# A change to a kernel

A Trainium2 kernel in raw Bass. Each change is traced through the code before it is run; then its result is given, and at the end why.

## The inputs

From the reference program:

~~~python
kernel_name = 'mk_recurrent_d2_jaxref_r4_41cfc6'
~~~

The reference program's inputs, by name, type and shape:

~~~text
L0_attn_x: float32 [4, 1024, 256]
L0_attn_qkv_w: float32 [256, 768]
L0_attn_qkv_b: float32 [768]
L0_attn_proj_w: float32 [256, 256]
L0_attn_proj_b: float32 [256]
L0_attn_rel_bias: float32 [127, 16]
L0_ffn_w_router: float32 [256, 32]
L0_ffn_w_gate: float32 [32, 256, 256]
L0_ffn_w_up: float32 [32, 256, 256]
L0_ffn_w_down: float32 [32, 256, 256]
L1_attn_Wq: float32 [256, 256]
L1_attn_bq: float32 [256]
L1_attn_Wk: float32 [256, 256]
L1_attn_bk: float32 [256]
L1_attn_Wv: float32 [256, 256]
L1_attn_bv: float32 [256]
L1_ffn_Wg: float32 [256, 8]
L1_ffn_bg: float32 [8]
L1_ffn_W1: float32 [8, 256, 1024]
L1_ffn_b1: float32 [8, 1024]
L1_ffn_W2: float32 [8, 1024, 256]
L1_ffn_b2: float32 [8, 256]
~~~

## The kernel

This version passes the check below. Parts that the changes do not touch are left out, as marked.

~~~python
import numpy as np
import concourse.bass as bass
from concourse import mybir
F32 = mybir.dt.float32
I32 = mybir.dt.int32
ALU = mybir.AluOpType
ACT = mybir.ActivationFunctionType
AX = mybir.AxisListType
P = 128
BATCH, SEQ, D = 4, 1024, 256
T = BATCH * SEQ
NT = T // P
KD = D // P
LN_EPS = 1e-5
HEADS, WIN = 16, 64
HD = D // HEADS
PAIRS = HEADS // 2
E0, F0 = 32, 256
CAP = -(-5 * T // (4 * E0))
SLOTS0 = E0 * CAP
E1, F1, TOPK = 8, 1024, 2
TILES1 = (T * TOPK + E1 * (P - 1)) // P
SLOTS1 = TILES1 * P
UNIT_EPS, TOPK_EPS = 1e-8, 1e-8
CONST_COLS = {}
def constants():
    p = np.arange(P)
    parts = [
# ... lines 29 to 33 left out
        ("iota0", np.tile(np.arange(E0), (P, 1))),
        ("iota0_low", np.tile(np.arange(E0) - E0, (P, 1))),
        ("iota1_low", np.tile(np.arange(E1) - E1, (P, 1))),
        ("tile_start", np.tile(np.arange(TILES1) * P, (P, 1))),
# ... lines 38 to 53 left out
CONSTS = constants()
class Mark:
    def __init__(self, stage):
        self.stage, self.awaited, self.count = stage, False, 0
def named(marks):
    if isinstance(marks, Mark):
        return [marks]
    return [x for m in marks or () for x in named(m)]
class Queue:
    def __init__(self, name):
        self.name, self.steps = name, []
    def add(self, stage, issue, after, dma=False):
        waits = named(after)
        for m in waits:
            m.awaited = True
        mark = Mark(f"{self.name}_{stage}")
        self.steps.append((issue, waits, mark, dma))
        return mark
    def count(self):
        values = {}
        for _, _, mark, dma in self.steps:
            if dma or mark.awaited:
                values[mark.stage] = values.get(mark.stage, 0) + (16 if dma else 1)
                mark.count = values[mark.stage]
        return values
    def emit(self, engine, sems):
        seen = {}
        for issue, waits, mark, dma in self.steps:
# ... lines 82 to 93 left out
def build(nc, a, out, stop_at=None):
    pe, dve, act, pool, sp = Queue("pe"), Queue("dve"), Queue("act"), Queue("pool"), Queue("sp")
    def mm(stage, o, lhsT, rhs, start, stop, after=()):
        return pe.add(stage, lambda e: e.matmul(o, lhsT, rhs, start=start, stop=stop), after)
    def turn(stage, o, i, ident, after=()):
        return pe.add(stage, lambda e: e.transpose(o, i, ident), after)
    def activate(stage, o, i, func, after=(), bias=0.0, scale=1.0):
        if func == ACT.Copy:
            return act.add(stage, lambda e: e.activation(o, i, func), after)
        return act.add(stage, lambda e: e.activation(o, i, func, bias=bias, scale=scale), after)
    def tt(stage, o, i0, i1, op, after=(), on=dve):
        return on.add(stage, lambda e: e.tensor_tensor(o, i0, i1, op), after)
    def ts(stage, o, i, s1, s2, op0, op1=None, after=(), on=dve):
        if op1 is None:
            return on.add(stage, lambda e: e.tensor_scalar(o, i, s1, None, op0), after)
        return on.add(stage, lambda e: e.tensor_scalar(o, i, s1, s2, op0, op1), after)
    def stt(stage, o, i0, s, i1, op0, op1, after=()):
        return dve.add(stage, lambda e: e.scalar_tensor_tensor(out=o, in0=i0, scalar=s, in1=i1, op0=op0, op1=op1),
                       after)
    def reduce(stage, o, i, op, after=()):
        return dve.add(stage, lambda e: e.tensor_reduce(o, i, AX.X, op), after)
    def copy(stage, o, i, after=(), on=dve):
        return on.add(stage, lambda e: e.tensor_copy(o, i), after)
    def recip(stage, o, i, after=()):
        return dve.add(stage, lambda e: e.reciprocal(o, i), after)
    def fill(stage, o, value, after=(), on=dve):
        return on.add(stage, lambda e: e.memset(o, value), after)
    def dma(stage, o, i, after=(), on=sp):
        return on.add(stage, lambda e: e.dma_start(o, i), after, dma=True)
    top = [16512]
    def place(name, shape, dtype=F32):
        size = 4
        for n in shape[1:]:
            size *= n
        t = nc.alloc_sbuf_tensor_at(name, list(shape), dtype, offset=top[0])
        top[0] += -(-size // 32) * 32
        assert top[0] <= 229344, (name, top[0])
        return t
    PS = nc.alloc_psum_tensor("PS", [P, 8, 512], F32)
    bank_busy = [[] for _ in range(8)]
    def dram(name, shape):
        return nc.dram_tensor(name, shape, F32, kind="Internal").ap()
    table0, result0 = dram("table0", (SLOTS0, D)), dram("result0", (SLOTS0, D))
    table1, result1 = dram("table1", (SLOTS1, D)), dram("result1", (SLOTS1, D))
    x1_dram, s1_dram = dram("x1_dram", (T, D)), dram("s1_dram", (T, D))
    const = place("const", [P, CONSTS[0].shape[1]])
    C = {n: const[:, lo:hi] for n, (lo, hi) in CONST_COLS.items()}
    const_in = dma("const", const[:, :], a["const"])
    ident = C["ident"]
    gate_eff = place("gate_eff", [P, NT])
    slot_put = place("slot_put", [P, NT], I32)
# ... lines 145 to 152 left out
    X = place("X", [P, NT, D])
    xn_base = top[0]
    XN = place("XN", [P, NT, D])
    after_xn = top[0]
    XT = place("XT", [P, NT // 2, KD, 2 * P])
    after_xt = top[0]
    s_base = top[0]
    S = place("S", [P, NT, D])
# ... lines 161 to 167 left out
        for lo in range(0, width, 8 * D):
# ... lines 169 to 173 left out
    def layernorm(g, ready):
        for t in range(g, g + 8):
            s = dve.add("ln_stat", lambda e, t=t: e.bn_stats(stats[:, t, :], X[:, t, :]), ready(t))
            m = dve.add("ln_aggr", lambda e, t=t: e.bn_aggr(mean_var[:, t, :], stats[:, t, :]), [s])
        r = ts("ln_var", rstd[:, g:g + 8], mean_var[:, g:g + 8, 1], LN_EPS, None, ALU.add, after=[m])
        r = activate("ln_sqrt", rstd[:, g:g + 8], rstd[:, g:g + 8], ACT.Sqrt, [r])
        r = recip("ln_rstd", rstd[:, g:g + 8], rstd[:, g:g + 8], [r])
        for t in range(g, g + 8):
            normed[t] = ts("ln_xn", XN[:, t, :], X[:, t, :], mean_var[:, t, 0:1], rstd[:, t:t + 1],
                           ALU.subtract, ALU.mult, [r])
        for t in range(g, g + 8, 2):
            b = (t // 2) % 2
            out_v = PS[:, b, :].rearrange("p (k n) -> p k n", k=KD)
            for k in range(KD):
                for j in range(2):
                    m = turn("ln_turn", out_v[:, k, j * P:(j + 1) * P], XN[:, t + j, k * P:(k + 1) * P], ident,
                             [normed[t + j], const_in, bank_busy[b]])
            turned[t // 2] = activate("ln_xt", XT[:, t // 2, :, :], out_v, ACT.Copy, [m])
            bank_busy[b] = [turned[t // 2]]
    def router_logits(L, router, router_in, n_e, turned, banks):
        per = 512 // n_e
        marks = []
        for i, b in enumerate(banks):
            for t in range(i * per, min((i + 1) * per, NT)):
                for k in range(KD):
                    o = PS[:, b, (t - i * per) * n_e:(t - i * per + 1) * n_e]
                    m = mm("router", o, XT[:, t // 2, k, (t % 2) * P:(t % 2 + 1) * P], router[:, k, :], k == 0, k == KD - 1,
                           [turned[t // 2], router_in, bank_busy[b]])
            marks.append(m)
        return marks
    def over_experts(v, n_e):
        return v.unsqueeze(2).to_broadcast([P, NT, n_e])
    def over_tiles(v, n_e):
        return v.unsqueeze(1).to_broadcast([P, NT, n_e])
    def first_best(scores, best, iota_low, n_e, tmp, hot, first, ready):
        m = tt("route", tmp, scores, over_experts(best, n_e), ALU.is_equal, [ready])
        m = stt("route", tmp, tmp, -float(n_e), over_tiles(iota_low, n_e), ALU.mult, ALU.add, [m])
        m = reduce("route", first, tmp, ALU.min, [m])
        m = ts("route", first, first, float(n_e), None, ALU.add, after=[m])
        return tt("route", hot, over_tiles(iota_low, n_e), over_experts(first, n_e), ALU.is_equal, [m])
# ... lines 214 to 242 left out
    def make_reset(reset, after):
        m = fill("route", reset, 1.0, after)
        return fill("route", reset[:, :, 0:1], 0.0, [m])
    def scatter(stage, table, slots, idx, row, after):
        return pool.add(stage, lambda e: e.indirect_dma_start(
            out=table, out_offset=bass.IndirectOffsetOnAxis(ap=idx, axis=0), in_=row, in_offset=None,
            bounds_check=slots - 1, oob_is_err=False), after, dma=True)
    def gather(stage, table, slots, idx, row, after):
        return pool.add(stage, lambda e: e.indirect_dma_start(
            out=row, out_offset=None, in_=table, in_offset=bass.IndirectOffsetOnAxis(ap=idx, axis=0),
            bounds_check=slots - 1, oob_is_err=False), after, dma=True)
    top[0] = work
    router0 = place("router0", [P, KD, E0])
    qkv_w = place("qkv_w", [P, KD, 3 * D])
    proj_w = place("proj_w", [P, 2, D])
    qkv_b = place("qkv_b", [P, 3 * KD])
    q_bias = place("q_bias", [P, 2, KD])
    v_bias = place("v_bias", [P, D])
    proj_b = place("proj_b", [P, D])
    rel = place("rel", [P, 4, KD, WIN])
    best0 = place("best0", [P, NT])
    first0 = place("first0", [P, NT])
    pos0 = place("pos0", [P, NT])
    taken0 = place("taken0", [P, NT])
    l0_work = top[0]
    router0_in = dma("router0", router0[:, :, :], a["w_router"].rearrange("(k p) e -> p k e", p=P))
    qkv_w_in = dma("qkv_w", qkv_w[:, :, :], a["qkv_w"].rearrange("(k p) n -> p k n", p=P))
    attn_in = [dma("attn_w", proj_w[:, :, :], a["proj_w"]),
               dma("attn_w", qkv_b[:, :], a["qkv_b"]),
               dma("attn_w", v_bias[:, :], a["v_b"].partition_broadcast(P)),
               dma("attn_w", proj_b[:, :], a["proj_b"].partition_broadcast(P)),
               dma("attn_w", rel[:, :, :, :], a["rel"])][-1]
    for g in range(0, NT, 8):
        layernorm(g, lambda t: [x_in[t // 4]])
    normed0, turned0 = list(normed), list(turned)
    top[0] = s_base + 8 * D * 4
    logit0 = place("logit0", [P, NT, E0])
    tmp0 = place("tmp0", [P, NT, E0])
    hot0 = place("hot0", [P, NT, E0])
    totals0 = place("totals0", [P, E0, NT])
    running0 = place("running0", [P, E0, NT])
    reset0 = place("reset0", [P, E0, NT])
    assert top[0] <= work
    routed = {}
    def routing0():
        lg_marks = router_logits(0, router0, router0_in, E0, turned0, [2, 3])
        per = 512 // E0
        reset_ready = make_reset(reset0[:, :, :], [])
        for i in range(2):
            m = copy("route", logit0[:, i * per:(i + 1) * per, :],
                     PS[:, 2 + i, :].rearrange("p (t e) -> p t e", e=E0), [lg_marks[i]])
            bank_busy[2 + i] = [m]
        mb = reduce("route", best0[:, :], logit0[:, :, :], ALU.max, [m])
        yield
        hot_ready = first_best(logit0[:, :, :], best0[:, :], C["iota0_low"], E0, tmp0[:, :, :], hot0[:, :, :],
                               first0[:, :], mb)
        pos_ready = count_before(hot0[:, :, :], E0, hot_ready, [4, 5, 6, 7], reset0[:, :, :], reset_ready,
                                 totals0[:, :, :], running0[:, :, :], tmp0[:, :, :])
        yield
        m = tt("route", tmp0[:, :, :], tmp0[:, :, :], hot0[:, :, :], ALU.mult, [pos_ready])
        m = reduce("route", pos0[:, :], tmp0[:, :, :], ALU.add, [m])
        tk = ts("route", taken0[:, :], pos0[:, :], float(CAP), None, ALU.is_lt, after=[m])
        m = stt("route", pos0[:, :], first0[:, :], float(CAP), pos0[:, :], ALU.mult, ALU.add, [tk])
        m = ts("route", pos0[:, :], pos0[:, :], float(SLOTS0), None, ALU.add, after=[m])
        m = stt("route", pos0[:, :], taken0[:, :], -float(2 * SLOTS0), pos0[:, :], ALU.mult, ALU.add, [m])
        m = ts("route", pos0[:, :], pos0[:, :], float(2 * SLOTS0), None, ALU.add, after=[m])
        put_ready = copy("route", slot_put[:, :], pos0[:, :], [m])
        for t in range(NT):
            routed["scattered"] = scatter("scatter0", table0, SLOTS0, slot_put[:, t:t + 1], XN[:, t, :],
                                          [put_ready, normed0[t], table_zeroed[0]])
        yield
        m = ts("route", pos0[:, :], pos0[:, :], float(SLOTS0 - 1), None, ALU.min, after=[put_ready])
        routed["get"] = copy("route", slot_get[:, :], pos0[:, :], [m])
        m = tt("route", logit0[:, :, :], logit0[:, :, :], over_experts(best0[:, :], E0), ALU.subtract, [hot_ready])
        m = activate("route_exp", logit0[:, :, :], logit0[:, :, :], ACT.Exp, [m])
        yield
        m = reduce("route", gate_eff[:, :], logit0[:, :, :], ALU.add, [m])
        m = recip("route", gate_eff[:, :], gate_eff[:, :], [m])
        routed["gate"] = tt("route", gate_eff[:, :], gate_eff[:, :], taken0[:, :], ALU.mult, [m, tk])
        yield
    UNITS, UW, UT, SR = NT // 2, 4, 2 * P, 3
    top[0] = l0_work
    Q2 = place("Q2", [P, 2, KD, UW, 2, WIN])
    KT = place("KT", [P, 2, KD, UT])
    V = place("V", [P, 2, 2, PAIRS, 2 * HD + 1])
    sc = place("sc", [P, SR, KD, UW, WIN])
    sc_max = place("sc_max", [P, SR, KD, UW])
    prob = place("prob", [P, SR, KD, UW, WIN])
    PT = place("PT", [P, 2, 4, KD, 2, P])
    inv_sum = place("inv_sum", [P, 2, PAIRS])
    O = place("O", [P, UW, PAIRS, HD])
    OT = place("OT", [P, 2, UT])
    y0 = place("y0", [P, 2, 2, D])
    top[0] = persistent_top
    GROUP = 4
    GT = GROUP * CAP // P
    rows0 = place("rows0", [P, 2, D])
    rowsT = place("rowsT", [P, 2, KD, GROUP * CAP])
    wgt0 = place("wgt0", [P, 2, 3, KD, F0])
    silu0 = place("silu0", [P, 2, KD, CAP])
    hT0 = place("hT0", [P, 2, KD, CAP])
    assert top[0] <= xn_base
    qb = None
    for e in range(2):
        qb = ts("q_bias", q_bias[:, e, :], qkv_b[:, 0:KD], C["head_scale"][:, e:e + 1], None, ALU.mult,
                after=[attn_in, const_in])
    v_ones = fill("v_ones", V[:, :, :, :, HD:HD + 1], 1.0, on=pool)
    SCORE_BANKS, MISC, PV_BANKS, GU_BANKS = [0, 1], [2, 3], [6, 7], [4, 5]
    turn_of = {"misc": 0, "gu": 0}
    def next_bank(kind, banks):
        turn_of[kind] += 1
        return banks[turn_of[kind] % 2]
    q_done, k_done, v_done, exp_done, pt_done, s_done = {}, {}, {}, {}, {}, {}
    q2_free, kt_free, v_free, pt_free = [[], []], [[], []], [[], []], [[], []]
    sc_free, prob_free = [[]] * SR, [[]] * SR
    o_free, ot_free, norm_done, ot_done = [], [], {}, {}
    def project_qk(u, which):
        i = u % 2
        b = next_bank("misc", MISC)
        for c in range(KD):
            for k in range(KD):
                col = which * D + c * P
                m = mm("qkv", PS[:, b, c * UT:(c + 1) * UT], qkv_w[:, k, col:col + P], XT[:, u, k, :],
                       k == 0, k == KD - 1, [qkv_w_in, turned0[u], bank_busy[b]])
        for c in range(KD):
            src = PS[:, b, c * UT:(c + 1) * UT]
            if which == 0:
                for e in range(2):
                    m2 = activate("q_out", Q2[:, i, c, :, e, :], src.rearrange("p (w q) -> p w q", w=UW),
                                  ACT.Identity, [m, qb, q2_free[i]], bias=q_bias[:, e, c:c + 1],
                                  scale=C["head_scale"][:, e:e + 1])
            else:
                m2 = activate("k_out", KT[:, i, c, :], src, ACT.Identity, [m, attn_in, kt_free[i]],
                              bias=qkv_b[:, KD + c:KD + c + 1])
        bank_busy[b] = [m2]
        (q_done, k_done)[which][u] = m2
    def project_v(u):
        i = u % 2
        b = next_bank("misc", MISC)
        for j in range(2):
            for k in range(KD):
                m = mm("qkv", PS[:, b, j * D:(j + 1) * D], XT[:, u, k, j * P:(j + 1) * P],
                       qkv_w[:, k, 2 * D:3 * D], k == 0, k == KD - 1, [qkv_w_in, turned0[u], bank_busy[b]])
        for e in range(2):
            src = PS[:, b, :].rearrange("p (j r e h) -> p j r e h", j=2, r=PAIRS, e=2)[:, :, :, e, :]
            vb = v_bias[:, :].rearrange("p (r e h) -> p r e h", r=PAIRS, e=2)[:, :, e, :]
            for j in range(2):
                m2 = tt("v_out", V[:, i, j, :, e * (HD + 1):e * (HD + 1) + HD], src[:, j], vb, ALU.add,
                        [m, attn_in, v_ones, v_free[i]])
        bank_busy[b] = [m2]
        v_done[u] = m2
    def score(s):
        u, g = divmod(s, 4)
        i, b, r = u % 2, SCORE_BANKS[s % 2], s % SR
        for c in range(KD):
            for w in range(UW):
                m = mm("scores", PS[:, b, (c * UW + w) * WIN:(c * UW + w + 1) * WIN],
                       Q2[32 * g:32 * g + 32, i, c, w, :, :].rearrange("p e q -> p (e q)"),
                       KT[32 * g:32 * g + 32, i, c, w * WIN:(w + 1) * WIN], True, True,
                       [q_done[u], k_done[u], bank_busy[b]])
        if g == 3:
            q2_free[i] = [m]
            kt_free[i] = [m]
        for c in range(KD):
            src = PS[:, b, c * UW * WIN:(c + 1) * UW * WIN].rearrange("p (w k) -> p w k", w=UW)
            m2 = tt("sc_bias", sc[:, r, c, :, :], src, rel[:, g, c, :].unsqueeze(1).to_broadcast([P, UW, WIN]),
                    ALU.add, [m, attn_in, sc_free[r]])
        bank_busy[b] = [m2]
        flat = sc[:, r, :, :, :].rearrange("p c w k -> p (c w) k")
        mx = sc_max[:, r, :, :].rearrange("p c w -> p (c w)")
        m = reduce("sc_max", mx, flat, ALU.max, [m2])
        m = tt("sc_sub", flat, flat, mx.unsqueeze(2).to_broadcast([P, KD * UW, WIN]), ALU.subtract, [m])
        exp_done[s] = activate("sc_exp", prob[:, r, :, :, :].rearrange("p c w k -> p (c w k)"),
                               sc[:, r, :, :, :].rearrange("p c w k -> p (c w k)"), ACT.Exp, [m, prob_free[r]])
        sc_free[r] = [exp_done[s]]
    def turn_probabilities(s):
        u, g = divmod(s, 4)
        r, b = s % SR, next_bank("misc", MISC)
        for c in range(KD):
            for wp in range(2):
                m = turn("p_turn", PS[:, b, (c * 2 + wp) * P:(c * 2 + wp + 1) * P],
                         prob[:, r, c, 2 * wp:2 * wp + 2, :].rearrange("p w k -> p (w k)"), ident,
                         [exp_done[s], bank_busy[b]])
        prob_free[r] = [m]
        pt_done[s] = activate("pt_out", PT[:, u % 2, g, :, :, :].rearrange("p c w n -> p (c w n)"), PS[:, b, :],
                              ACT.Copy, [m, pt_free[u % 2]])
        bank_busy[b] = [pt_done[s]]
    def attend(u, wp):
        i = u % 2
        for w2 in range(2):
            for g in range(4):
                for c in range(KD):
                    pair = 4 * c + g
                    m = mm("pv", PS[:, PV_BANKS[w2], pair * (2 * HD + 1):(pair + 1) * (2 * HD + 1)],
                           PT[64 * w2:64 * w2 + 64, i, g, c, wp, :], V[64 * w2:64 * w2 + 64, i, wp, pair, :],
                           True, True, [[pt_done[4 * u + x] for x in range(4)], v_done[u],
                                        [bank_busy[x] for x in PV_BANKS]])
        if wp == 1:
            v_free[i] = [m]
            pt_free[i] = [m]
        av = PS[:, PV_BANKS[0]:PV_BANKS[1] + 1, 0:PAIRS * (2 * HD + 1)].rearrange("p w (r n) -> p w r n", r=PAIRS)
        r = recip("pv_inv", inv_sum[:, :, :], av[:, :, :, HD], [m, norm_done.get("last")])
        for e in range(2):
            rows = slice(64 * e, 64 * e + 64)
            n = tt("pv_norm", O[rows, 2 * wp:2 * wp + 2, :, :],
                   av[rows, :, :, e * (HD + 1):e * (HD + 1) + HD],
                   inv_sum[rows, :, :].unsqueeze(3).to_broadcast([64, 2, PAIRS, HD]), ALU.mult, [r, list(o_free)])
        for x in PV_BANKS:
            bank_busy[x] = [n]
        norm_done["last"] = norm_done[u] = n
    def turn_heads(u):
        b = next_bank("misc", MISC)
        for w in range(UW):
            m = turn("o_turn", PS[:, b, w * P:(w + 1) * P], O[:, w, :, :].rearrange("p r h -> p (r h)"), ident,
                     [norm_done[u], bank_busy[b]])
        o_free[:] = [m]
        m2 = activate("ot_out", OT[:, :, :].rearrange("p e (w q) -> p w e q", w=UW),
                      PS[:, b, :].rearrange("p (w e q) -> p w e q", w=UW, e=2), ACT.Copy, [m, list(ot_free)])
        bank_busy[b] = [m2]
        ot_done[u] = m2
    def project_out(u):
        b = next_bank("misc", MISC)
        for j in range(2):
            for e in range(2):
                m = mm("proj", PS[:, b, j * D:(j + 1) * D], OT[:, e, j * P:(j + 1) * P], proj_w[:, e, :],
                       e == 0, e == 1, [ot_done[u], attn_in, bank_busy[b]])
        ot_free[:] = [m]
        s_done[u] = tt("s_out", S[:, 2 * u:2 * u + 2, :], PS[:, b, :].rearrange("p (j d) -> p j d", j=2),
                       proj_b[:, :].unsqueeze(1).to_broadcast([P, 2, D]), ALU.add,
                       [m, table_zeroed, routed["gate"]])
        bank_busy[b] = [s_done[u]]
# ... lines 474 to 476 left out
    def expert0():
# ... lines 478 to 482 left out
        def load_weights(ex):
            i = ex % 2
            for n, name in enumerate(("w_gate", "w_up", "w_down")):
                m = dma(f"w0_{i}", wgt0[:, i, n, :, :], a[name][ex].rearrange("(k p) n -> p k n", p=P), w_free[i])
            return m
# ... lines 488 to 505 left out
        for ex in range(E0):
# ... lines 507 to 537 left out
            h_free[i] = [m]
            c1 = copy("y0", y0[:, i, 0, :], PS[:, b, 0:D], [m, y_stored[i]])
            c2 = copy("y0", y0[0:tail, i, 1, :], PS[0:tail, b, D:2 * D], [])
            bank_busy[b] = [c2]
            at = ex * CAP
# ... lines 543 to 545 left out
    def advance(generator, n=1):
        for _ in range(n):
            next(generator, None)
    routing, experts = routing0(), expert0()
    advance(routing)
    project_qk(0, 0)
    project_qk(0, 1)
    project_v(0)
    advance(routing, 2)
    score(0)
    score(1)
    for s in range(4 * UNITS):
        u, g = divmod(s, 4)
        if s + 2 < 4 * UNITS and (g >= 2) is False:
            score(s + 2)
        if u + 1 < UNITS and g < 3:
            (lambda: project_qk(u + 1, 0), lambda: project_qk(u + 1, 1), lambda: project_v(u + 1))[g]()
        if u >= 1:
            advance(experts, 2)
            if g < 2:
                attend(u - 1, g)
            elif g == 2:
                turn_heads(u - 1)
            else:
                project_out(u - 1)
        else:
            advance(routing)
        if s + 2 < 4 * UNITS and g >= 2:
            score(s + 2)
        turn_probabilities(s)
# ... lines 576 to 590 left out
    top[0] = persistent_top
# ... lines 592 to 609 left out
    top[0] = work
    NB = D + 1
    RN = E1 + 3
# ... lines 613 to 625 left out
    CH = 2 * P
    z_base = top[0]
    Z = place("Z", [P, 3, 3, 2, CH])
    z_top = top[0]
    SQ = place("SQ", [P, 2, 3, 2, CH])
    MAG = place("MAG", [P, 3, 3, CH])
    pr_base = top[0]
    PR = place("PR", [P, 2, 4, CH])
    RUN = place("RUN", [P, 2, 2, CH])
    U = place("U", [P, 2, 2, CH])
    s1 = place("s1", [P, 2, 2, D])
    attn1_top = top[0]
    top[0] = z_base
# ... lines 639 to 642 left out
    top[0] = pr_base
    got0 = place("got0", [P, 2, 4, D])
    QQ, KK, VV = 0, 1, 2
# ... lines 646 to 654 left out
    for n in range(3):
        for c in range(KD):
            for k in range(KD):
                m = mm("wf", PS[:, c, 0:NB], Wn[:, n, k, c * P:(c + 1) * P], dft[:, k, :], k == 0, k == KD - 1,
                       [wn_in[n], dft_in, bank_busy[c]])
            wf_ready = copy("wf_out", Wf[:, n, c, :], PS[:, c, 0:NB], [m])
            bank_busy[c] = [wf_ready]
        for part in range(2):
            for k in range(KD):
                m = mm("bf", PS[:, 2, 2 * n + part:2 * n + part + 1], dft[:, k, part * P:(part + 1) * P],
                       bn[:, n, k:k + 1], k == 0, k == KD - 1, [bank_busy[2]])
        r = copy("b_rep", b_rep[:, :, :], bn[:, n, :].unsqueeze(2).to_broadcast([P, KD, P]), [dft_in, m])
        for k in range(KD):
            m = mm("bf", PS[:, 2, 8 + n:9 + n], b_rep[:, k, :], dft[:, k, D:NB], k == 0, k == KD - 1, [r])
    copy("bf_out", bf[:, :, :], PS[:, 2, 0:6].rearrange("p (n r) -> p n r", n=3), [m])
    bf_ready = copy("bf_out", nyq_b[:, :], PS[:, 2, 8:11], [m])
    bank_busy[2] = [bf_ready]
    router1_ready = copy("rn_out", router1[:, :, E1:RN].rearrange("p k n -> p n k"), Wf[:, :, :, D], [wf_ready])
    nyq_reset_ready = fill("nyq", nyq_reset[:, :].rearrange("p (b t) -> p b t", b=BATCH)[:, :, 0:1], 0.0,
                           [fill("nyq", nyq_reset[:, :], 1.0, layer0_end)])
    x1_ready, x1_saved = [], []
    got_free = [layer0_end] * 2
    x1_view = x1_dram.rearrange("(t p) d -> p t d", p=P)
    def combine0(q):
        i = q % 2
        for j in range(4):
            t = 4 * q + j
            gm = gather(f"got0_{i}", result0, SLOTS0, slot_get[:, t:t + 1], got0[:, i, j, :],
                        [routed["get"], y_written, got_free[i]])
        for j in range(4):
            t = 4 * q + j
            m = stt("mix0", got0[:, i, j, :], got0[:, i, j, :], gate_eff[:, t:t + 1], XN[:, t, :], ALU.mult, ALU.add,
                    [gm, routed["gate"]])
        m = activate("silu_mix0", got0[:, i, :, :], got0[:, i, :, :], ACT.Silu, [m])
        four = slice(4 * q, 4 * q + 4)
        m = tt("mix0", got0[:, i, :, :], got0[:, i, :, :], S[:, four, :], ALU.mult, [m, s_done[last]])
        m = tt("mix0", X[:, four, :], X[:, four, :], got0[:, i, :, :], ALU.add, [m, x_again[q]])
        got_free[i] = [m]
        x1_saved.append(dma("x1_save", x1_view[:, four, :], X[:, four, :], [m]))
        x1_ready.append(m)
    ROUTER_BANK = 7
    for g in range(0, NT, 8):
# ... lines 697 to 712 left out
    CHUNKS, PER_BATCH = T // CH, SEQ // CH
# ... lines 714 to 733 left out
    def magnitudes(ch):
        root_of[ch] = activate("mag_sqrt", MAG[:, ch % 3, :, :], MAG[:, ch % 3, :, :], ACT.Sqrt, [mag_of[ch]])
# ... lines 736 to 751 left out
        m2 = tt("bind", PR[:, 0, 3, :], z(KK, 1), z(VV, 0), ALU.mult, w)
# ... lines 753 to 755 left out
        for part, (x0, x1, op, mk) in enumerate(((0, 1, ALU.subtract, m1), (2, 3, ALU.add, m2))):
# ... lines 757 to 762 left out
        on = pool if ch in UNBIND_ON_POOL else dve
        w = [qn, runs, pr_free[1]]
        m1 = tt("unbind", PR[:, 1, 0:2, :], RUN[:, i, :, :], Z[:, i3, QQ, :, :], ALU.mult, w, on=on)
        m2 = tt("unbind", PR[:, 1, 2, :], RUN[:, i, 1, :], z(QQ, 0), ALU.mult, w, on=on)
# ... lines 767 to 774 left out
    def inverse(ch):
        i, b = ch % 2, 6 + ch % 2
        for j in range(2):
            for part in range(2):
                m = mm("idft", PS[:, b, j * D:(j + 1) * D], U[:, i, part, j * P:(j + 1) * P], inv[:, part, :],
                       part == 0, part == 1, [bound[ch], bank_busy[b]])
        u_free[i] = [m]
        c = activate("s1_out", s1[:, i, :, :].rearrange("p j d -> p (j d)"), PS[:, b, :], ACT.Copy, [m, s1_free[i]])
        bank_busy[b] = [c]
        s1_free[i] = [dma(f"s1_save{i}", s1_dram[ch * CH:(ch + 1) * CH, :].rearrange("(t p) d -> p t d", p=P),
                          s1[:, i, :, :], [c])]
    UNBIND_ON_POOL = range(11, CHUNKS)
# ... lines 787 to 796 left out
    bank_busy[ROUTER_BANK] = [n]
# ... lines 798 to 815 left out
    bank_busy[7] = [n]
# ... lines 817 to 820 left out
    bank_busy[6] = [n]
# ... lines 822 to 843 left out
    bank_busy[6] = [nyq_ready]
    def routing1_rest():
        m = tt("route", sum1[:, :], best1[:, 0, :], best1[:, 1, :], ALU.add, [hot1_ready])
        m = ts("route", sum1[:, :], sum1[:, :], TOPK_EPS, None, ALU.add, after=[m])
        m = recip("route", sum1[:, :], sum1[:, :], [m])
        for k in range(TOPK):
            w = tt("route", weight1[:, k, :], best1[:, k, :], sum1[:, :], ALU.mult, [m])
        m = tt("route", owner[:, :, :], pad_end[:, :].unsqueeze(1).to_broadcast([P, TILES1, E1]),
               C["tile_start"].unsqueeze(2).to_broadcast([P, TILES1, E1]), ALU.is_le, [slot1_ready])
        m = reduce("route", owner_f[:, :], owner[:, :, :], ALU.add, [m])
        m = ts("route", owner_f[:, :], owner_f[:, :], float(E1 - 1), None, ALU.min, after=[m])
        return w, copy("route", tile_expert[:, :], owner_f[0:1, :], [m])
    top[0] = persistent_top
    W1 = place("W1", [P, E1, KD, F1])
    assert top[0] == after_xn
    KF = F1 // P
# ... lines 860 to 862 left out
    SCATTERS = 6
    def load_w1(ex, after):
        return dma("w1", W1[:, ex, :, :], a["W1"][ex].rearrange("(k p) n -> p k n", p=P), after)
    def load_w2(ex, after):
        return dma("w2", W2[:, ex, :, :], a["W2"][ex].rearrange("(k p) n -> p k n", p=P), after)
    XT_EXPERTS = 4
# ... lines 869 to 895 left out
    top[0] = work
# ... lines 897 to 908 left out
    HID_BANKS, HT_BANKS, Y_BANKS, TURN_BANKS = (0, 1), (2, 3), (4, 5), (6, 7)
    expert_on, xg_in, xgT_ready, hid_copied, hid_done = {}, {}, {}, {}, {}
    HALF = KF // 2
    def load_expert(queue, n):
        def issue(e):
            expert_on[queue.name] = e.value_load(tile_expert[0:1, n:n + 1], min_val=0, max_val=E1 - 1)
        queue.add("expert", issue, [owner_ready])
    def load_rows(n):
        xg_in[n] = dma(f"xg{n % 3}", xg[:, n % 3, :], table1[n * P:(n + 1) * P, :], [scattered1, xg_free[n % 3]])
    def turn_tile(n):
        i, b = n % 2, TURN_BANKS[n % 2]
        for k in range(KD):
            m = turn("xg_turn", PS[:, b, k * P:(k + 1) * P], xg[:, n % 3, k * P:(k + 1) * P], ident,
                     [xg_in[n], bank_busy[b]])
        xg_free[n % 3] = [m]
        xgT_ready[n] = activate("xgT_out", xgT[:, i, :, :].rearrange("p k n -> p (k n)"), PS[:, b, 0:KD * P],
                                ACT.Copy, [m, xgT_free[i]])
        bank_busy[b] = [xgT_ready[n]]
    def first_product(n):
# ... lines 928 to 930 left out
        for half in range(2):
            b = HID_BANKS[half]
            cols = slice(half * HALF * P, (half + 1) * HALF * P)
            for k in range(KD):
                def issue(e, b=b, k=k, cols=cols):
                    w = W1[:, bass.ds(expert_on["pe"], 1), k, cols].rearrange("p o n -> p (o n)")
                    return e.matmul(PS[:, b, :], xgT[:, i, k, :], w, start=(k == 0), stop=(k == KD - 1))
# ... lines 938 to 956 left out
            def add_bias(e, b=b, cs=cs):
                bias = b1[:, bass.ds(expert_on["dve"], 1), cs].rearrange("p o c -> p (o c)")
                return e.tensor_tensor(hidT[:, i, cs, :], PS[:, b, :].rearrange("p (c n) -> p c n", n=P),
                                       bias.unsqueeze(2).to_broadcast([P, HALF, P]), ALU.add)
# ... lines 961 to 969 left out
            def issue(e, c=c):
                w = W2[:, bass.ds(expert_on["pe"], 1), c, :].rearrange("p o n -> p (o n)")
                return e.matmul(PS[:, b, 0:D], hidT[:, i, c, :], w, start=(c == 0), stop=(c == KF - 1))
            m = pe.add("w2", issue, [hid_done[n][c // HALF], w2_in, bank_busy[b]])
        hidT_free[i] = [m]
        def add_bias(e):
            bias = b2[:, bass.ds(expert_on["dve"], 1), :].rearrange("p o n -> p (o n)")
            return e.tensor_tensor(y1[:, i, :], PS[:, b, 0:D], bias, ALU.add)
        m = dve.add("b2", add_bias, [m, b_in, y1_free[i]])
        bank_busy[b] = [m]
# ... lines 980 to 995 left out
    top[0] = persistent_top
# ... lines 997 to 1026 left out
def replay(nc, queues, finish, sp):
    sp.add("end", lambda e: e.nop(), finish)
    sems = {}
    for q in queues:
        for stage in q.count():
            sems[stage] = nc.alloc_semaphore(stage)
# ... lines 1033 to 1039 left out
STOP_AT = None
def kernel(**inputs):
# ... lines 1042 to 1050 left out
    data = {
        "const": const, "dft": dft, "inv": inv,
        "x": as_np["L0_attn_x"].reshape(T, D),
        "qkv_w": as_np["L0_attn_qkv_w"], "proj_w": proj, "proj_b": as_np["L0_attn_proj_b"],
        "qkv_b": as_np["L0_attn_qkv_b"].reshape(3 * KD, P).T, "v_b": as_np["L0_attn_qkv_b"][2 * D:],
        "rel": rel, "w_router": as_np["L0_ffn_w_router"], "w_gate": as_np["L0_ffn_w_gate"],
# ... lines 1057 to 1063 left out
    for name, v in data.items():
        arrays[f"in_{name}"] = np.ascontiguousarray(v)
        a[name] = nc.dram_tensor(f"in_{name}", v.shape, mybir.dt.from_np(v.dtype), kind="ExternalInput").ap()
    out = nc.dram_tensor("out", (T, D), F32, kind="ExternalOutput").ap()
# ... lines 1068 to 1071 left out
~~~

## The check

Each version is built for the chip and then run in the instruction-level simulator with its race detector on. The run must end, and the outputs must be finite and agree with the reference within bounds. A version can fail by a data race, a semaphore race, a deadlock, NaN or inf, wrong values, a read of memory that it has not written, or a refusal by the build. The simulator fills memory that was never written with NaN and refuses most reads of bytes that still belong to an earlier tile. The race detector takes semaphore waits and drains, with what follows from them, as order. Queue order serves between TensorE's matmuls and transposes, except in the row-tile case below; on another engine it does not order a compute instruction's write after an earlier compute instruction's read, whatever the distance. It also counts as data races, when nothing orders them, two engines on one PSUM bank and 32-partition quadrant, reads included; two matmuls from different row tiles of one tiling mode into one bank and quadrant; and two Pool instructions in which different Q7 cores both read or both write the same 16 partitions, the cores being counted from each operand's start partition. A wait on an engine's compute instruction covers its earlier compute instructions. Most reads of SBUF or PSUM bytes last written under another tensor's name are refused, padding included.

## Change 1, to the kernel above

~~~diff
--- before.py
+++ after.py
@@ -2,6 +2,7 @@
 import concourse.bass as bass
 from concourse import mybir
 F32 = mybir.dt.float32
+F32R = mybir.dt.float32r
 I32 = mybir.dt.int32
 ALU = mybir.AluOpType
 ACT = mybir.ActivationFunctionType
@@ -95,6 +96,10 @@
     pe, dve, act, pool, sp = Queue("pe"), Queue("dve"), Queue("act"), Queue("pool"), Queue("sp")
     def mm(stage, o, lhsT, rhs, start, stop, after=()):
         return pe.add(stage, lambda e: e.matmul(o, lhsT, rhs, start=start, stop=stop), after)
+    def mm3(stage, o, lhsT, rhs, start, stop, after=()):
+        mm(stage, o, lhsT[0], rhs[0], start, False, after)
+        mm(stage, o, lhsT[0], rhs[1], False, False)
+        return mm(stage, o, lhsT[1], rhs[0], False, stop)
     def turn(stage, o, i, ident, after=()):
         return pe.add(stage, lambda e: e.transpose(o, i, ident), after)
     def activate(stage, o, i, func, after=(), bias=0.0, scale=1.0):
@@ -134,6 +139,7 @@
     def dram(name, shape):
         return nc.dram_tensor(name, shape, F32, kind="Internal").ap()
     table0, result0 = dram("table0", (SLOTS0, D)), dram("result0", (SLOTS0, D))
+    xn_dram = dram("xn_dram", (T, D))
     table1, result1 = dram("table1", (SLOTS1, D)), dram("result1", (SLOTS1, D))
     x1_dram, s1_dram = dram("x1_dram", (T, D)), dram("s1_dram", (T, D))
     const = place("const", [P, CONSTS[0].shape[1]])
@@ -253,7 +259,7 @@
             bounds_check=slots - 1, oob_is_err=False), after, dma=True)
     top[0] = work
     router0 = place("router0", [P, KD, E0])
-    qkv_w = place("qkv_w", [P, KD, 3 * D])
+    qkv_w = [place(f"qkv_w_{part}", [P, KD, 3 * D], F32R) for part in ("hi", "lo")]
     proj_w = place("proj_w", [P, 2, D])
     qkv_b = place("qkv_b", [P, 3 * KD])
     q_bias = place("q_bias", [P, 2, KD])
@@ -265,8 +271,9 @@
     pos0 = place("pos0", [P, NT])
     taken0 = place("taken0", [P, NT])
     l0_work = top[0]
+    qkv_w_raw = place("qkv_w_raw", [P, KD, 3 * D])
     router0_in = dma("router0", router0[:, :, :], a["w_router"].rearrange("(k p) e -> p k e", p=P))
-    qkv_w_in = dma("qkv_w", qkv_w[:, :, :], a["qkv_w"].rearrange("(k p) n -> p k n", p=P))
+    qkv_w_in = dma("qkv_w", qkv_w_raw[:, :, :], a["qkv_w"].rearrange("(k p) n -> p k n", p=P))
     attn_in = [dma("attn_w", proj_w[:, :, :], a["proj_w"]),
                dma("attn_w", qkv_b[:, :], a["qkv_b"]),
                dma("attn_w", v_bias[:, :], a["v_b"].partition_broadcast(P)),
@@ -275,6 +282,9 @@
     for g in range(0, NT, 8):
         layernorm(g, lambda t: [x_in[t // 4]])
     normed0, turned0 = list(normed), list(turned)
+    xn_view = xn_dram.rearrange("(t p) d -> p t d", p=P)
+    for lo in range(0, NT, 8):
+        xn_saved = dma("xn_save", xn_view[:, lo:lo + 8, :], XN[:, lo:lo + 8, :], [normed0[lo + 7]])
     top[0] = s_base + 8 * D * 4
     logit0 = place("logit0", [P, NT, E0])
     tmp0 = place("tmp0", [P, NT, E0])
@@ -321,18 +331,23 @@
         routed["gate"] = tt("route", gate_eff[:, :], gate_eff[:, :], taken0[:, :], ALU.mult, [m, tk])
         yield
     UNITS, UW, UT, SR = NT // 2, 4, 2 * P, 3
-    top[0] = l0_work
-    Q2 = place("Q2", [P, 2, KD, UW, 2, WIN])
-    KT = place("KT", [P, 2, KD, UT])
-    V = place("V", [P, 2, 2, PAIRS, 2 * HD + 1])
+    VW = 2 * HD + 2
+    parts = ("hi", "lo")
+    XU = [place(f"XU_{part}", [P, 2, KD, UT], F32R) for part in parts]
+    Q2 = [place(f"Q2_{part}", [P, 2, KD, UW, 2, WIN], F32R) for part in parts]
+    KT = [place(f"KT_{part}", [P, 2, KD, UT], F32R) for part in parts]
+    V = [place(f"V_{part}", [P, 2, 2, PAIRS, VW], F32R) for part in parts]
+    qk_raw = place("qk_raw", [P, 2, KD, UT])
+    v_raw = place("v_raw", [P, 2, PAIRS, VW])
     sc = place("sc", [P, SR, KD, UW, WIN])
     sc_max = place("sc_max", [P, SR, KD, UW])
-    prob = place("prob", [P, SR, KD, UW, WIN])
-    PT = place("PT", [P, 2, 4, KD, 2, P])
     inv_sum = place("inv_sum", [P, 2, PAIRS])
     O = place("O", [P, UW, PAIRS, HD])
     OT = place("OT", [P, 2, UT])
     y0 = place("y0", [P, 2, 2, D])
+    top[0] = xn_base
+    PT = [place(f"PT_{part}", [P, 2, 4, KD, 2, P], F32R) for part in parts]
+    assert top[0] <= after_xn
     top[0] = persistent_top
     GROUP = 4
     GT = GROUP * CAP // P
@@ -346,7 +361,10 @@
     for e in range(2):
         qb = ts("q_bias", q_bias[:, e, :], qkv_b[:, 0:KD], C["head_scale"][:, e:e + 1], None, ALU.mult,
                 after=[attn_in, const_in])
-    v_ones = fill("v_ones", V[:, :, :, :, HD:HD + 1], 1.0, on=pool)
+    v_ones = [fill("v_ones", v_raw[:, :, :, HD:HD + 1], 1.0, on=pool),
+              fill("v_ones", v_raw[:, :, :, VW - 1:VW], 0.0, on=pool)]
+    m = copy("w_split", qkv_w[0][:, :, :], qkv_w_raw[:, :, :], [qkv_w_in])
+    qkv_w_split = tt("w_split", qkv_w[1][:, :, :], qkv_w_raw[:, :, :], qkv_w[0][:, :, :].bitcast(F32), ALU.subtract, [m])
     SCORE_BANKS, MISC, PV_BANKS, GU_BANKS = [0, 1], [2, 3], [6, 7], [4, 5]
     turn_of = {"misc": 0, "gu": 0}
     def next_bank(kind, banks):
@@ -354,52 +372,72 @@
         return banks[turn_of[kind] % 2]
     q_done, k_done, v_done, exp_done, pt_done, s_done = {}, {}, {}, {}, {}, {}
     q2_free, kt_free, v_free, pt_free = [[], []], [[], []], [[], []], [[], []]
-    sc_free, prob_free = [[]] * SR, [[]] * SR
+    sc_free, xu_free, raw_free, x_split = [[]] * SR, [[], []], [[qkv_w_split]] * 3, {}
     o_free, ot_free, norm_done, ot_done = [], [], {}, {}
+    def split_x(u):
+        i = u % 2
+        m = activate("x_hi", XU[0][:, i, :, :], XT[:, u, :, :], ACT.Copy, [turned0[u], xu_free[i]])
+        x_split[u] = tt("x_lo", XU[1][:, i, :, :], XT[:, u, :, :], XU[0][:, i, :, :].bitcast(F32), ALU.subtract, [m],
+                        on=pool)
     def project_qk(u, which):
         i = u % 2
         b = next_bank("misc", MISC)
         for c in range(KD):
             for k in range(KD):
-                col = which * D + c * P
-                m = mm("qkv", PS[:, b, c * UT:(c + 1) * UT], qkv_w[:, k, col:col + P], XT[:, u, k, :],
-                       k == 0, k == KD - 1, [qkv_w_in, turned0[u], bank_busy[b]])
+                cols = slice(which * D + c * P, which * D + (c + 1) * P)
+                m = mm3("qkv", PS[:, b, c * UT:(c + 1) * UT], [w[:, k, cols] for w in qkv_w],
+                        [x[:, i, k, :] for x in XU], k == 0, k == KD - 1,
+                        [qkv_w_split, x_split[u], bank_busy[b]])
         for c in range(KD):
-            src = PS[:, b, c * UT:(c + 1) * UT]
-            if which == 0:
-                for e in range(2):
-                    m2 = activate("q_out", Q2[:, i, c, :, e, :], src.rearrange("p (w q) -> p w q", w=UW),
-                                  ACT.Identity, [m, qb, q2_free[i]], bias=q_bias[:, e, c:c + 1],
-                                  scale=C["head_scale"][:, e:e + 1])
-            else:
-                m2 = activate("k_out", KT[:, i, c, :], src, ACT.Identity, [m, attn_in, kt_free[i]],
-                              bias=qkv_b[:, KD + c:KD + c + 1])
-        bank_busy[b] = [m2]
-        (q_done, k_done)[which][u] = m2
+            bias = qkv_b[:, which * KD + c:which * KD + c + 1]
+            raw = activate("qk_raw", qk_raw[:, which, c, :], PS[:, b, c * UT:(c + 1) * UT], ACT.Identity,
+                           [m, attn_in, raw_free[which]], bias=bias)
+        bank_busy[b] = [raw]
+        if which == 0:
+            last_lo = []
+            for e in range(2):
+                raw_view = qk_raw[:, 0, :, :].rearrange("p c (w q) -> p (c w) q", w=UW)
+                hi, lo = [q[:, i, :, :, e, :].rearrange("p c w q -> p (c w) q") for q in Q2]
+                scale = C["head_scale"][:, e:e + 1]
+                m = activate("q_hi", hi, raw_view, ACT.Identity, [raw, const_in, q2_free[i]], scale=scale)
+                last_lo.append(stt("q_lo", lo, raw_view, scale, hi.bitcast(F32), ALU.mult, ALU.subtract, [m]))
+            q_done[u] = raw_free[0] = last_lo
+        else:
+            hi, lo = [x[:, i, :, :] for x in KT]
+            m = activate("k_hi", hi, qk_raw[:, 1, :, :], ACT.Copy, [raw, kt_free[i]])
+            lo_done = tt("k_lo", lo, qk_raw[:, 1, :, :], hi.bitcast(F32), ALU.subtract, [m], on=pool)
+            k_done[u] = raw_free[1] = [lo_done]
     def project_v(u):
         i = u % 2
         b = next_bank("misc", MISC)
         for j in range(2):
             for k in range(KD):
-                m = mm("qkv", PS[:, b, j * D:(j + 1) * D], XT[:, u, k, j * P:(j + 1) * P],
-                       qkv_w[:, k, 2 * D:3 * D], k == 0, k == KD - 1, [qkv_w_in, turned0[u], bank_busy[b]])
+                m = mm3("qkv", PS[:, b, j * D:(j + 1) * D], [x[:, i, k, j * P:(j + 1) * P] for x in XU],
+                        [w[:, k, 2 * D:3 * D] for w in qkv_w], k == 0, k == KD - 1,
+                        [qkv_w_split, x_split[u], bank_busy[b]])
+        xu_free[i] = [m]
         for e in range(2):
             src = PS[:, b, :].rearrange("p (j r e h) -> p j r e h", j=2, r=PAIRS, e=2)[:, :, :, e, :]
             vb = v_bias[:, :].rearrange("p (r e h) -> p r e h", r=PAIRS, e=2)[:, :, e, :]
             for j in range(2):
-                m2 = tt("v_out", V[:, i, j, :, e * (HD + 1):e * (HD + 1) + HD], src[:, j], vb, ALU.add,
-                        [m, attn_in, v_ones, v_free[i]])
+                m2 = tt("v_out", v_raw[:, j, :, e * (HD + 1):e * (HD + 1) + HD], src[:, j], vb, ALU.add,
+                        [m, attn_in, v_ones, raw_free[2]])
         bank_busy[b] = [m2]
-        v_done[u] = m2
+        hi, lo = [x[:, i, :, :, :].rearrange("p j r n -> p (j r n)") for x in V]
+        raw_view = v_raw[:, :, :, :].rearrange("p j r n -> p (j r n)")
+        m = activate("v_hi", hi, raw_view, ACT.Copy, [m2, v_free[i]])
+        lo_done = tt("v_lo", lo, raw_view, hi.bitcast(F32), ALU.subtract, [m], on=pool)
+        v_done[u] = raw_free[2] = [lo_done]
     def score(s):
         u, g = divmod(s, 4)
         i, b, r = u % 2, SCORE_BANKS[s % 2], s % SR
         for c in range(KD):
             for w in range(UW):
-                m = mm("scores", PS[:, b, (c * UW + w) * WIN:(c * UW + w + 1) * WIN],
-                       Q2[32 * g:32 * g + 32, i, c, w, :, :].rearrange("p e q -> p (e q)"),
-                       KT[32 * g:32 * g + 32, i, c, w * WIN:(w + 1) * WIN], True, True,
-                       [q_done[u], k_done[u], bank_busy[b]])
+                rows = slice(32 * g, 32 * g + 32)
+                m = mm3("scores", PS[:, b, (c * UW + w) * WIN:(c * UW + w + 1) * WIN],
+                        [q[rows, i, c, w, :, :].rearrange("p e q -> p (e q)") for q in Q2],
+                        [x[rows, i, c, w * WIN:(w + 1) * WIN] for x in KT], True, True,
+                        [q_done[u], k_done[u], bank_busy[b]])
         if g == 3:
             q2_free[i] = [m]
             kt_free[i] = [m]
@@ -412,20 +450,20 @@
         mx = sc_max[:, r, :, :].rearrange("p c w -> p (c w)")
         m = reduce("sc_max", mx, flat, ALU.max, [m2])
         m = tt("sc_sub", flat, flat, mx.unsqueeze(2).to_broadcast([P, KD * UW, WIN]), ALU.subtract, [m])
-        exp_done[s] = activate("sc_exp", prob[:, r, :, :, :].rearrange("p c w k -> p (c w k)"),
-                               sc[:, r, :, :, :].rearrange("p c w k -> p (c w k)"), ACT.Exp, [m, prob_free[r]])
-        sc_free[r] = [exp_done[s]]
+        exp_done[s] = activate("sc_exp", sc[:, r, :, :, :].rearrange("p c w k -> p (c w k)"),
+                               sc[:, r, :, :, :].rearrange("p c w k -> p (c w k)"), ACT.Exp, [m])
     def turn_probabilities(s):
         u, g = divmod(s, 4)
         r, b = s % SR, next_bank("misc", MISC)
         for c in range(KD):
             for wp in range(2):
                 m = turn("p_turn", PS[:, b, (c * 2 + wp) * P:(c * 2 + wp + 1) * P],
-                         prob[:, r, c, 2 * wp:2 * wp + 2, :].rearrange("p w k -> p (w k)"), ident,
+                         sc[:, r, c, 2 * wp:2 * wp + 2, :].rearrange("p w k -> p (w k)"), ident,
                          [exp_done[s], bank_busy[b]])
-        prob_free[r] = [m]
-        pt_done[s] = activate("pt_out", PT[:, u % 2, g, :, :, :].rearrange("p c w n -> p (c w n)"), PS[:, b, :],
-                              ACT.Copy, [m, pt_free[u % 2]])
+        sc_free[r] = [m]
+        hi, lo = [x[:, u % 2, g, :, :, :].rearrange("p c w n -> p (c w n)") for x in PT]
+        m = activate("pt_hi", hi, PS[:, b, :], ACT.Copy, [m, pt_free[u % 2]])
+        pt_done[s] = tt("pt_lo", lo, PS[:, b, :], hi.bitcast(F32), ALU.subtract, [m])
         bank_busy[b] = [pt_done[s]]
     def attend(u, wp):
         i = u % 2
@@ -433,14 +471,15 @@
             for g in range(4):
                 for c in range(KD):
                     pair = 4 * c + g
-                    m = mm("pv", PS[:, PV_BANKS[w2], pair * (2 * HD + 1):(pair + 1) * (2 * HD + 1)],
-                           PT[64 * w2:64 * w2 + 64, i, g, c, wp, :], V[64 * w2:64 * w2 + 64, i, wp, pair, :],
-                           True, True, [[pt_done[4 * u + x] for x in range(4)], v_done[u],
-                                        [bank_busy[x] for x in PV_BANKS]])
+                    rows = slice(64 * w2, 64 * w2 + 64)
+                    m = mm3("pv", PS[:, PV_BANKS[w2], pair * VW:(pair + 1) * VW],
+                            [x[rows, i, g, c, wp, :] for x in PT], [x[rows, i, wp, pair, :] for x in V],
+                            True, True, [[pt_done[4 * u + x] for x in range(4)], v_done[u],
+                                         [bank_busy[x] for x in PV_BANKS]])
         if wp == 1:
             v_free[i] = [m]
             pt_free[i] = [m]
-        av = PS[:, PV_BANKS[0]:PV_BANKS[1] + 1, 0:PAIRS * (2 * HD + 1)].rearrange("p w (r n) -> p w r n", r=PAIRS)
+        av = PS[:, PV_BANKS[0]:PV_BANKS[1] + 1, 0:PAIRS * VW].rearrange("p w (r n) -> p w r n", r=PAIRS)
         r = recip("pv_inv", inv_sum[:, :, :], av[:, :, :, HD], [m, norm_done.get("last")])
         for e in range(2):
             rows = slice(64 * e, 64 * e + 64)
@@ -548,16 +587,20 @@
             next(generator, None)
     routing, experts = routing0(), expert0()
     advance(routing)
+    split_x(0)
     project_qk(0, 0)
     project_qk(0, 1)
     project_v(0)
     advance(routing, 2)
+    pt_free = [[routed["scattered"], xn_saved]] * 2
     score(0)
     score(1)
     for s in range(4 * UNITS):
         u, g = divmod(s, 4)
         if s + 2 < 4 * UNITS and (g >= 2) is False:
             score(s + 2)
+        if u + 1 < UNITS and g == 0:
+            split_x(u + 1)
         if u + 1 < UNITS and g < 3:
             (lambda: project_qk(u + 1, 0), lambda: project_qk(u + 1, 1), lambda: project_v(u + 1))[g]()
         if u >= 1:
@@ -672,6 +715,8 @@
     router1_ready = copy("rn_out", router1[:, :, E1:RN].rearrange("p k n -> p n k"), Wf[:, :, :, D], [wf_ready])
     nyq_reset_ready = fill("nyq", nyq_reset[:, :].rearrange("p (b t) -> p b t", b=BATCH)[:, :, 0:1], 0.0,
                            [fill("nyq", nyq_reset[:, :], 1.0, layer0_end)])
+    xn_again = [dma(f"xna{i}", XN[:, 4 * i:4 * i + 4, :], xn_view[:, 4 * i:4 * i + 4, :],
+                    [pt_free, xn_saved]) for i in range(NT // 4)]
     x1_ready, x1_saved = [], []
     got_free = [layer0_end] * 2
     x1_view = x1_dram.rearrange("(t p) d -> p t d", p=P)
@@ -684,7 +729,7 @@
         for j in range(4):
             t = 4 * q + j
             m = stt("mix0", got0[:, i, j, :], got0[:, i, j, :], gate_eff[:, t:t + 1], XN[:, t, :], ALU.mult, ALU.add,
-                    [gm, routed["gate"]])
+                    [gm, routed["gate"], xn_again[q]])
         m = activate("silu_mix0", got0[:, i, :, :], got0[:, i, :, :], ACT.Silu, [m])
         four = slice(4 * q, 4 * q + 4)
         m = tt("mix0", got0[:, i, :, :], got0[:, i, :, :], S[:, four, :], ALU.mult, [m, s_done[last]])
~~~

### Trace

1. The hunks, in order.
- `F32R` is added, and `mm3` makes three matmuls into one output with operands given as (hi, lo) pairs.
- `xn_dram` is a new internal DRAM tensor of (T, D).
- `qkv_w` becomes two F32R tensors at `work`, and `qkv_w_raw` is placed after `l0_work = top[0]`; the weight DMA lands in it.
- `xn_saved` makes four DMAs of `XN` to DRAM.
- At `UNITS`, the line `top[0] = l0_work` goes. `XU`, `Q2`, `KT`, `V` become pairs; `qk_raw` and `v_raw` are new; `prob` goes; `PT` moves to `xn_base`.
- `v_ones` fills `v_raw`; `w_split` fills the two `qkv_w` parts.
- `split_x`, `project_qk`, `project_v`, `score`, `turn_probabilities` and `attend` use the pairs. Banks 0 to 3, 6 and 7 are as before.
- The driver calls `split_x` and rebinds `pt_free`; `xn_again` reloads `XN` and `combine0` waits for it.

2. `mm3` accumulation. The first product has `start` as given, then `False`, then `False` with `stop`. For `project_qk`, k=0 and c=0 gives start, add, add; k=1 gives three adds. For c=1, the start is another one in the same bank, but the c=0 group is complete by then, so clearing its has_written bits costs nothing. The Trainium skill's PSUM page says the clear takes bits and not data. In `score` and `attend`, each group of three finishes before the next starts. Products hi·hi, hi·lo and lo·hi are the right three terms. This closes.

3. PSUM widths. `VW` = 34, and 8 × 34 = 272 columns, under 512. `av[:, :, :, HD]` is column 16 of each pair, the ones column; `VW - 1` = 33 is filled with 0.0, so no part of `v_raw` is unwritten: columns 0–15, 16, 17–32 and 33 all have a writer. The e=1 slice is 17 to 33, disjoint from 33. Fine.

4. `pt_lo` reads bank `b` on VectorE after `pt_hi` on ScalarE: `[m]` is the `pt_hi` mark, so the two reads of one bank are ordered, and `bank_busy[b]` is `pt_done[s]`. One PSUM input only. The Pool instructions `x_lo`, `k_lo` and `v_lo` all read SBUF only. No illegal operand shows here.

5. `XN` under `PT`. Each `PT` part is 2·4·2·2·128·4 = 16384 bytes, so two are 32768, exactly `XN`. `pt_free = [[routed["scattered"], xn_saved]] * 2` covers the scatters (one stage, a sum of 32 × 16) and the four saves. The transposes of `XN` come before, through `turned0` and `x_split`. `xn_again` waits for `pt_free`, which then holds the last `pv` matmul of each slot. This closes.

6. Where do `XU` and its followers start, now that `top[0] = l0_work` is removed? The last assignment before them is `top[0] = s_base + 8 * D * 4`, that is s_base + 8192. Then `logit0`, `tmp0`, `hot0`, `totals0`, `running0` and `reset0` take 32·32·4 = 4096 bytes each, 24576 in all. `routing0` is only a definition and places nothing. So top[0] at `XU` is s_base + 32768, which is the end of `S` (32·256·4 = 32768), and `assert top[0] <= work` says that it is at or below `work`. It is not past `qkv_w_raw`.

7. How far is `work` above that point? Call the gap g. In the passing code, from `work`: `router0` 256, `qkv_w` 6144, `proj_w` 2048, `qkv_b` 32, `q_bias` 32, `v_bias` 1024, `proj_b` 1024, `rel` 2048, four of 128, giving 13120; then `Q2` 8192, `KT` 4096, `V` 4224, `sc` 6144, `sc_max` 96, `prob` 6144, `PT` 16384, `inv_sum` 64, `O` 2048, `OT` 2048, `y0` 4096, giving 66656. That passed `top[0] <= 229344`, so work ≤ 162688. The end of `S` is at least 16512 + 4 × 32768 = 147584. So g is at most 15104, although lines 161 to 167 are left out.

8. The new block from the end of `S`: `XU` 0–8192, `Q2` 8192–24576, `KT` to 32768, `V` to 41472, `qk_raw` to 45568, and on to about 62 KB. The tensors at `work` are `router0` at g, `qkv_w_hi` at g+256 to g+6400, `qkv_w_lo` to g+12544, then `proj_w` and the biases to g+19264, then `qkv_w_raw` to g+25408. All of these lie under the new block for every possible g. They are live: `qkv_w` is read for every unit, `rel` and `proj_w` likewise.

9. Does anything order the writers? `w_split` on VectorE waits only for `qkv_w_in` and follows the layernorm there. `x_hi` is `activate("x_hi", XU[0][:, i, :, :], ..., [turned0[u], xu_free[i]])`; for u=0 `xu_free` is empty, so it waits for no `w_split` and for no router matmul. `x_lo` on Pool waits for `x_hi` only. For u=0, x_hi writes 0–2048 and x_lo 4096–6144. With a small g (up to 5887) x_lo meets `qkv_w_hi`, and with g below 2048 x_hi meets `router0`, which TensorE reads in `router`. Two engines write the same bytes with no wait between them.

10. Is a large g an escape? With g up to 15104, `Q2` (8192–24576) covers weights instead. `q_hi` waits for `raw`, hence the query matmuls of that unit, but `project_qk(0, 1)` and `project_v(0)` then read `qkv_w` on TensorE with no order to that write. Other bytes are shared too: `rel`, `proj_w` or `qkv_w_raw` can lie beneath `Q2` and `KT`. A race remains.

11. What follows it? Any later `qkv` matmul reads weight bytes last written under `XU` or `Q2`, which the check also refuses. That read comes after the overwriting store, and the store is itself unordered with the earlier write, so the race is met first if reported at the access.

12. Forecast: the overlap is certain from printed lines, since no line resets `top[0]` before `XU`. The first fault expected is a data race between `x_hi`/`x_lo` and `w_split` or the router matmuls; a refused read of another tensor's bytes is the nearest alternative, and wrong values would come only behind both.

Verdict before the run: it fails with a data race (chance of passing: 3 in 100).

### Result

The version read memory that it had not written, or went out of bounds.

~~~text
RuntimeError: Attempt to read data for sbuf tensor router0_63 (id: 20) accessed memory that's potentially conflicting with
  - XU_hi_83 (line 133, 
~~~

## Trying a fix

Step 6 found the start of this fault, and step 9 the pair: without `top[0] = l0_work`, `XU` starts at the end of `S`. The message's `XU_hi_83` then lies over `router0_63`, which the router matmuls read. The repair needs that reset, and smaller buffers for the space.

~~~diff
--- before.py
+++ after.py
@@ -332,9 +332,10 @@
         yield
     UNITS, UW, UT, SR = NT // 2, 4, 2 * P, 3
+    top[0] = l0_work
     VW = 2 * HD + 2
     parts = ("hi", "lo")
-    XU = [place(f"XU_{part}", [P, 2, KD, UT], F32R) for part in parts]
-    Q2 = [place(f"Q2_{part}", [P, 2, KD, UW, 2, WIN], F32R) for part in parts]
-    KT = [place(f"KT_{part}", [P, 2, KD, UT], F32R) for part in parts]
+    XU = [place(f"XU_{part}", [P, 1, KD, UT], F32R) for part in parts]
+    Q2 = [place(f"Q2_{part}", [P, 1, KD, UW, 2, WIN], F32R) for part in parts]
+    KT = [place(f"KT_{part}", [P, 1, KD, UT], F32R) for part in parts]
     V = [place(f"V_{part}", [P, 2, 2, PAIRS, VW], F32R) for part in parts]
     qk_raw = place("qk_raw", [P, 2, KD, UT])
@@ -373,13 +374,13 @@
     q_done, k_done, v_done, exp_done, pt_done, s_done = {}, {}, {}, {}, {}, {}
     q2_free, kt_free, v_free, pt_free = [[], []], [[], []], [[], []], [[], []]
-    sc_free, xu_free, raw_free, x_split = [[]] * SR, [[], []], [[qkv_w_split]] * 3, {}
+    sc_free, xu_free, raw_free, x_split = [[]] * SR, [[qkv_w_split]], [[qkv_w_split]] * 3, {}
     o_free, ot_free, norm_done, ot_done = [], [], {}, {}
     def split_x(u):
-        i = u % 2
+        i = 0
         m = activate("x_hi", XU[0][:, i, :, :], XT[:, u, :, :], ACT.Copy, [turned0[u], xu_free[i]])
         x_split[u] = tt("x_lo", XU[1][:, i, :, :], XT[:, u, :, :], XU[0][:, i, :, :].bitcast(F32), ALU.subtract, [m],
                         on=pool)
     def project_qk(u, which):
-        i = u % 2
+        i = 0
         b = next_bank("misc", MISC)
         for c in range(KD):
@@ -413,8 +414,8 @@
         for j in range(2):
             for k in range(KD):
-                m = mm3("qkv", PS[:, b, j * D:(j + 1) * D], [x[:, i, k, j * P:(j + 1) * P] for x in XU],
+                m = mm3("qkv", PS[:, b, j * D:(j + 1) * D], [x[:, 0, k, j * P:(j + 1) * P] for x in XU],
                         [w[:, k, 2 * D:3 * D] for w in qkv_w], k == 0, k == KD - 1,
                         [qkv_w_split, x_split[u], bank_busy[b]])
-        xu_free[i] = [m]
+        xu_free[0] = [m]
         for e in range(2):
             src = PS[:, b, :].rearrange("p (j r e h) -> p j r e h", j=2, r=PAIRS, e=2)[:, :, :, e, :]
@@ -431,5 +432,5 @@
     def score(s):
         u, g = divmod(s, 4)
-        i, b, r = u % 2, SCORE_BANKS[s % 2], s % SR
+        i, b, r = 0, SCORE_BANKS[s % 2], s % SR
         for c in range(KD):
             for w in range(UW):
@@ -602,6 +603,6 @@
         if u + 1 < UNITS and g == 0:
             split_x(u + 1)
-        if u + 1 < UNITS and g < 3:
-            (lambda: project_qk(u + 1, 0), lambda: project_qk(u + 1, 1), lambda: project_v(u + 1))[g]()
+        if u + 1 < UNITS and g > 0:
+            (lambda: project_qk(u + 1, 0), lambda: project_qk(u + 1, 1), lambda: project_v(u + 1))[g - 1]()
         if u >= 1:
             advance(experts, 2)
~~~

One slot each for `XU`, `Q2` and `KT` saves 16384 bytes: 19264 + 45856 = 65120 from `work`, below the proven 66656. Projections at g = 1, 2, 3 follow the previous unit's last readers. `qkv_w_raw` shares bytes with `XU` and `Q2`, so `xu_free` starts from `qkv_w_split`; `Q2` follows through the matmuls. The remaining risk is a build rule on the F32R products or a wait in left-out lines. Chance of passing: 75 in 100.

The patched version passed the check.

The run confirms that the patched layout builds, fits and passes; it was not run on a chip. The patch cures the fault, because `XU` no longer shares bytes with `router0`. It gives up the second slots of `XU`, `Q2` and `KT`, and so some overlap between units. The starting wait on `qkv_w_split` in `xu_free` and the new projection order were not tested alone. The same wait in `raw_free` guards no shared bytes, since `qk_raw` and `v_raw` start past `qkv_w_raw`, and could go.

## Why change 1 failed

The deciding rule is the check's: most reads of SBUF or PSUM bytes last written under another tensor's name are refused. Before the change `top[0] = l0_work` put the attention block past the weights, so no write of it could reach a tensor that the router matmuls or the projections read.

On a chip (not run) weights would be overwritten too: the code puts `XU` and `Q2` over `qkv_w`, which later units still read.

The trace in hindsight. Steps 6 to 9 found the cause, and their byte counts recount correctly.

Step 11 went wrong. It noted that the check "also refuses" such a read, then assumed that "the race is met first if reported at the access". Nothing printed says that the store is reported before the refused read. It also looked at later `qkv` reads, although the router matmuls of step 9 come sooner: `advance(routing)` queues them before `split_x(0)`, and the last of them wait for the same `ln_xt` that `x_hi` follows in its queue. Weighing that near read against the check's sentence on another tensor's name would have favoured the refused read. Step 12 and the verdict carry the same mistake: they put the data race first and the refused read only as the nearest alternative.

The race named is real by the code, since no wait orders the two engines, but no message shows it. The patched version has neither it nor the overlap of `Q2` with `qkv_w`. Where its block shares bytes with `qkv_w_raw`, `XU` waits for `qkv_w_split` directly and `Q2` through the projection matmuls.

To carry over. When a change removes or moves a reset of the placement cursor, work out where the next tensors land and which live tensors lie there. If an unordered writer covers bytes that are soon read under the old name, weigh the refused read against the race. A wait that orders the write before the read removes the race but not the refusal.
